# A change to a kernel

A Trainium2 kernel in raw Bass. Each change is traced through the code before it is run; then its result is given, and at the end why.

## The inputs

From the reference program:

~~~python
kernel_name = 'mk_seq_postln_d1_jaxref_r4_98ecc4'
~~~

The reference program's inputs, by name, type and shape:

~~~text
L0_attn_hidden: float32 [8, 512, 512]
L0_attn_time_decay: float32 [512]
L0_attn_time_first: float32 [512]
L0_attn_time_mix_key: float32 [1, 1, 512]
L0_attn_time_mix_value: float32 [1, 1, 512]
L0_attn_time_mix_receptance: float32 [1, 1, 512]
L0_attn_Wk: float32 [512, 512]
L0_attn_Wv: float32 [512, 512]
L0_attn_Wr: float32 [512, 512]
L0_attn_Wo: float32 [512, 512]
L0_ffn_router_w: float32 [8, 512]
L0_ffn_down_w: float32 [8, 16, 512]
L0_ffn_up_w: float32 [8, 512, 16]
~~~

## The kernel

This version passes the check below. Parts that the changes do not touch are left out, as marked.

~~~python
from contextlib import ExitStack
import concourse.bass as bass
from concourse import mybir
F32 = mybir.dt.float32
F32R = mybir.dt.float32r
ALU = mybir.AluOpType
ACT = mybir.ActivationFunctionType
AX = mybir.AxisListType
NB, T, H = 8, 512, 512
C = H // 128
NT = T // 128
E, I = 8, 16
EI = E * I
HD = EI + E
# ... lines 15 to 20 stand in the diff
        def sb(name, shape, dt=F32):
            return ctx.enter_context(nc.sbuf_tensor(name, shape, dt))
        def bank(name, n=1):
            return ctx.enter_context(nc.psum_tensor(name, [128, 512 * n], F32))
        def sem(name):
# ... lines 26 to 53 stand in the diff
        HS = sb("HS", [128, NT, HD])
        AGT = sb("AGT", [128, T])
        GS = sb("GS", [128, 3, NT * E])
        GM = sb("GM", [128, 3, NT])
        LN = [[sb(f"ST{i}", [128, NT, 6]), sb(f"MV{i}", [128, NT, 2]), sb(f"LV{i}", [128, NT]),
               sb(f"RS{i}", [128, NT]), sb(f"NM{i}", [128, NT])] for i in range(2)]
        PK, PR = bank("PK"), bank("PR")
        PV = [bank("PV0"), bank("PV1")]
        PY = bank("PY", 2)
        PX = [bank("PX0"), bank("PX1")]
        TD, TF, NTD, CC, NCC = (CST[:, i, :] for i in range(5))
# ... lines 65 to 73 stand in the diff
        SLOTS = range(U + 11)
        def unit(u):
            return 0 <= u < U
        def batch(b):
# ... lines 78 to 117 stand in the diff
                    store(b, n)
            for n in range(NT):
# ... lines 120 to 163 stand in the diff
                    eng.wait_ge(q["rw"], C * (b + 1))
                    eng.wait_ge(q["hc"], b)
                    if b == 0:
                        eng.wait_ge(q["wo"], 16)
                if n >= 2:
# ... lines 169 to 175 stand in the diff
                b, n = divmod(t, NT)
                if t == 0:
                    eng.wait_ge(q["idn"], 1)
                if n == 0:
                    eng.wait_ge(q["res2"], NT * b)
                if n >= 2:
                    eng.wait_ge(q["x1t"], t - 1)
                eng.wait_ge(q["nrm"], t + 1)
                for c in range(C):
                    last = eng.transpose(PX[t % 2][:, 128 * c:128 * c + 128],
                                         XN[b % 2][:, n, 128 * c:128 * c + 128], IDN[:, :])
                last.then_inc(q["tr"], 1)
            def hidden(t):
                b, n = divmod(t, NT)
                if t == 0:
                    eng.wait_ge(q["dr"], 16)
                if n == 0:
                    eng.wait_ge(q["res"], NT * (b + 1))
                eng.wait_ge(q["x1t"], t + 1)
                o = 512 * (n // 2) + HD * (n % 2)
                for c in range(C):
                    last = eng.matmul(PY[:, o:o + HD], X1T[:, c, 128 * n:128 * n + 128], DR[:, c, :],
                                      start=(c == 0), stop=(c == C - 1))
                last.then_inc(q["h"], 1)
            def ffn_turn(b):
                eng.wait_ge(q["agd"], b + 1)
                for n in range(NT):
                    last = eng.transpose(PX[0][:, 128 * n:128 * n + 128], S2[:, 128 * n:128 * n + 128],
                                         IDN[:, :])
                last.then_inc(q["agt"], 1)
            def ffn_up(t):
                b, n = divmod(t, NT)
                if t == 0:
                    eng.wait_ge(q["up"], 16)
                eng.wait_ge(q["agc"], b + 1)
                if n >= 2:
                    eng.wait_ge(q["res2"], t - 1)
                eng.matmul(PX[(n + 1) % 2][:, :], AGT[:, 128 * n:128 * n + 128], UP[:, :],
                           start=True, stop=True).then_inc(q["up_"], 1)
            for s in SLOTS:
                b, j = divmod(s, C)
                t1, t2, t3 = (NT * (b - i) for i in (1, 2, 3))
# ... lines 218 to 264 stand in the diff
                act("ex1", ex[:, 0:2, :], ex[:, 0:2, :], ACT.Exp, scale=-1.0)
                eng.wait_ge(q["rl"], 4 * u + 4)
                act("ex2", ex[:, 2:4, :], ex[:, 2:4, :], ACT.Exp, scale=-1.0)
            def receptance(u):
                eng.wait_ge(q["r"], u + 1)
                if u >= 2:
                    eng.wait_ge(q["q"], u - 1)
                act("ab", TT[u % 2][:, :], PR[:, :], ACT.Abs)
                if u >= 2:
                    eng.wait_ge(q["rw"], u - 1)
                act("n", NN[u % 2][:, :], PR[:, :], ACT.Relu, scale=-1.0)
                eng.wait_ge(q["ab"], u + 1)
                act("t", TT[u % 2][:, :], TT[u % 2][:, :], ACT.Exp, scale=-1.0)
            def log_g(u):
                eng.wait_ge(q["g"], u + 1)
                act("ln", TT[u % 2][:, :], TT[u % 2][:, :], ACT.Ln)
# ... lines 281 to 293 stand in the diff
                eng.wait_ge(q["ag" + x_], NT * (b + 1))
                act("lv" + x_, lv[:, :], mv[:, :, 1], ACT.Ln, bias=EPC)
                eng.wait_ge(q["lv" + x_], b + 1)
                act("rs" + x_, rs[:, :], lv[:, :], ACT.Exp, scale=-0.5)
            def normalise(b, k):
                x_ = "2" if k else ""
                _, _, _, rs, nm = LN[k]
                eng.wait_ge(q["nm" + x_], b + 1)
                for n in range(NT):
                    act("nrm" + x_, XN[b % 2][:, n, :], XN[b % 2][:, n, :], ACT.Identity,
                        bias=nm[:, n:n + 1], scale=rs[:, n:n + 1])
            def turned(t):
                b, n = divmod(t, NT)
                eng.wait_ge(q["tr"], t + 1)
                if n == 0:
                    eng.wait_ge(q["agt"], b)
                act("x1t", X1T[:, :, 128 * n:128 * n + 128],
                    PX[t % 2][:, :].rearrange("p (c t) -> p c t", c=C), ACT.Copy)
            def ffn_copy(b):
                eng.wait_ge(q["h"], NT * (b + 1))
                eng.wait_ge(q["agd"], b)
                act("hc", HS[:, :, :].rearrange("p (a n) h -> p a (n h)", a=2),
                    PY[:, :].rearrange("p (a h) -> p a h", a=2)[:, :, 0:2 * HD], ACT.Copy)
            def ffn_in(b):
# ... lines 318 to 321 left out
                act("sn", s2, hid, ACT.Relu, scale=-1.0)
                eng.wait_ge(q["sa"], b + 1)
                act("se", S1, S1, ACT.Exp, scale=-1.0)
# ... lines 325 to 327 left out
                act("sl", S1, S1, ACT.Ln, bias=ONE)
            def ffn_mid(b):
                eng.wait_ge(q["sq"], b + 1)
                act("sg", S1, S1, ACT.Exp, scale=-1.0)
            def ffn_out(b):
                eng.wait_ge(q["agt"], b + 1)
                eng.wait_ge(q["up_"], NT * b)
# ... lines 335 to 379 stand in the diff
        def _(eng):
            def scan_max(u):
                j = u % C
                eng.wait_ge(q["k"], u + 1)
                eng.wait_ge(q["w"], u)
                eng.tensor_tensor_scan(M[:, 1:T + 1], TD[:, j:j + 1].to_broadcast([128, T]), PK[:, :], NEG,
                                       ALU.add, ALU.max).then_inc(q["m"], 1)
# ... lines 387 to 458 stand in the diff
            def residual(t, k):
                x_ = "2" if k else ""
                b, n = divmod(t, NT)
# ... lines 462 to 468 stand in the diff
                    eng.wait_ge(q["up_"], t + 1)
                    y = PX[(n + 1) % 2][:, :]
                eng.tensor_tensor(xn, xn, y, ALU.add).then_inc(q["res" + x_], 1)
            def stats(t, k):
                x_ = "2" if k else ""
                b, n = divmod(t, NT)
                st, mv, *_ = LN[k]
                xn = XN[b % 2][:, n, :]
                eng.wait_ge(q["res" + x_], t + 1)
                eng.bn_stats(st[:, n, :], xn).then_inc(q["st" + x_], 1)
            def moments(t, k):
                x_ = "2" if k else ""
                b, n = divmod(t, NT)
                st, mv, *_ = LN[k]
                eng.wait_ge(q["st" + x_], t + 1)
                if n == 0:
                    eng.wait_ge(q["lv" + x_], b)
                eng.bn_aggr(mv[:, n, :], st[:, n, :]).then_inc(q["ag" + x_], 1)
            def offsets(b, k):
                x_ = "2" if k else ""
                _, mv, _, rs, nm = LN[k]
                eng.wait_ge(q["rs" + x_], b + 1)
                eng.wait_ge(q["nrm" + x_], NT * b)
                eng.scalar_tensor_tensor(out=nm[:, :], in0=mv[:, :, 0], scalar=-1.0, in1=rs[:, :],
                                         op0=ALU.mult, op1=ALU.mult).then_inc(q["nm" + x_], 1)
# ... lines 494 to 497 left out
            def gate_max(b):
# ... lines 499 to 501 left out
            def gate_less(b):
                lg = HS[:, :, EI:HD]
                eng.wait_ge(q["gm"], b + 1)
                eng.tensor_tensor(row(0), lg, over(GM[:, 0, :]), ALU.subtract).then_inc(q["gd"], 1)
            def gate_top(b):
                def pick(k):
                    return row(1).unsqueeze(k).to_broadcast([128, NT, E, E])
                gt, eq = (g.rearrange("p (n e f) -> p n e f", n=NT, e=E) for g in (GT, EQ))
                tri = TRI[:, :].rearrange("p (e f) -> p e f", e=E).unsqueeze(1).to_broadcast([128, NT, E, E])
                def total():
                    eng.wait_ge(q["gx"], b + 1)
                    eng.tensor_reduce(GM[:, 1, :], row(0), AX.X, ALU.add).then_inc(q["gs"], 1)
                def inverse():
                    eng.wait_ge(q["gs"], b + 1)
                    eng.reciprocal(GM[:, 2, :], GM[:, 1, :]).then_inc(q["gr"], 1)
                def weights():
                    eng.wait_ge(q["gr"], b + 1)
                    eng.tensor_tensor(row(1), row(0), over(GM[:, 2, :]), ALU.mult).then_inc(q["gw"], 1)
                def equal():
                    eng.wait_ge(q["gw"], b + 1)
                    eng.tensor_tensor(eq, pick(2), pick(3), ALU.is_equal).then_inc(q["ge"], 1)
                def greater():
                    eng.tensor_tensor(gt, pick(2), pick(3), ALU.is_gt).then_inc(q["gt"], 1)
                def earlier():
                    if b == 0:
                        eng.wait_ge(q["tri"], 16)
                    eng.wait_ge(q["ge"], b + 1)
                    eng.tensor_tensor(eq, eq, tri, ALU.mult).then_inc(q["gq"], 1)
                def ahead():
                    eng.wait_ge(q["gq"], b + 1)
                    eng.wait_ge(q["gt"], b + 1)
                    eng.tensor_tensor(GT, GT, EQ, ALU.add).then_inc(q["ga"], 1)
                def rank():
                    eng.wait_ge(q["ga"], b + 1)
                    eng.tensor_reduce(row(2), gt, AX.X, ALU.add).then_inc(q["gk"], 1)
                def top():
                    eng.wait_ge(q["gk"], b + 1)
                    eng.scalar_tensor_tensor(out=GS[:, 2, :], in0=GS[:, 2, :], scalar=2.0, in1=GS[:, 1, :],
                                             op0=ALU.is_lt, op1=ALU.mult).then_inc(q["gg"], 1)
                return [total, inverse, weights, equal, greater, earlier, ahead, rank, top]
            def silu_log(b):
                eng.wait_ge(q["sl"], b + 1)
                eng.wait_ge(q["sn"], b + 1)
                eng.tensor_tensor(S1, S1, S2, ALU.add).then_inc(q["sq"], 1)
            def silu(b):
                s1 = S1.rearrange("p (n h) -> p n h", n=NT)
                eng.wait_ge(q["sg"], b + 1)
                eng.tensor_tensor(s1, s1, HS[:, :, 0:EI], ALU.mult).then_inc(q["sh"], 1)
            def silu_gate(b):
                eng.wait_ge(q["sh"], b + 1)
                eng.wait_ge(q["gg"], b + 1)
                a = S1.rearrange("p (n i) -> p n i", i=I)
                o = S2.rearrange("p (n i) -> p n i", i=I)
                eng.tensor_tensor(o, a, GS[:, 2, :].unsqueeze(2).to_broadcast([128, NT * E, I]), ALU.mult)\
                   .then_inc(q["agd"], 1)
            def slot(s):
                b, j = divmod(s, C)
                t1, t2, t3 = (NT * (b - i) for i in (1, 2, 3))
# ... lines 560 to 642 stand in the diff
        @block.gpsimd
# ... lines 644 to 689 stand in the diff
                    denominator(s - 1)
                if j == 3 and batch(b + 1):
                    lows(b + 1, 1)
def kernel(L0_attn_hidden, L0_attn_time_decay, L0_attn_time_first, L0_attn_time_mix_key,
           L0_attn_time_mix_value, L0_attn_time_mix_receptance, L0_attn_Wk, L0_attn_Wv, L0_attn_Wr,
           L0_attn_Wo, L0_ffn_router_w, L0_ffn_down_w, L0_ffn_up_w):
    import numpy as np
    import concourse.bacc as bacc
    from concourse.bass_utils import run_bass_kernel_spmd
# ... lines 699 to 702 left out
    down = np.asarray(L0_ffn_down_w).reshape(EI, H)
    arrays = {
        "x": x,
        "xt": np.ascontiguousarray(x.transpose(0, 2, 1)),
        "vec": np.ascontiguousarray(np.stack(rows).transpose(2, 0, 1)),
        "wk": np.ascontiguousarray(L0_attn_Wk),
        "wv": np.ascontiguousarray(L0_attn_Wv),
        "wr": np.ascontiguousarray(L0_attn_Wr),
        "wo": np.ascontiguousarray(L0_attn_Wo),
        "dr": np.ascontiguousarray(np.concatenate([down, np.asarray(L0_ffn_router_w)]).T),
        "up": np.ascontiguousarray(np.asarray(L0_ffn_up_w).transpose(0, 2, 1).reshape(EI, H)),
        "tri": np.broadcast_to(np.tril(np.ones((E, E), np.float32), -1).reshape(1, E * E), (128, E * E)).copy(),
# ... lines 715 to 718 left out
    out = nc.dram_tensor("out_0", (NB, T, H), F32, kind="ExternalOutput").ap()
# ... lines 720 to 722 left out
~~~

## The check

Each version is built for the chip and then run in the instruction-level simulator with its race detector on. The run must end, and the outputs must be finite and agree with the reference within bounds. A version can fail by a data race, a semaphore race, a deadlock, NaN or inf, wrong values, a read of memory that it has not written, or a refusal by the build. The simulator fills memory that was never written with NaN and refuses most reads of bytes that still belong to an earlier tile.

## Change 1, to the kernel above

~~~diff
--- before.py
+++ after.py
@@ -15,6 +15,8 @@
 U = NB * C
 NEG = -1e38
 EPS = 1e-5
+NKT = 3
+NRW = 7
 TABLES = "natural_log_exp_and_others"
 def rwkv_moe_postln(nc, x, xt, vec, wk, wv, wr, wo, dr, up, tri, out):
     with ExitStack() as ctx:
@@ -26,28 +28,27 @@
             return ctx.enter_context(nc.semaphore(name))
         WKH, WKL = sb("WKH", [128, C, H], F32R), sb("WKL", [128, C, H], F32R)
         WVH, WVL = sb("WVH", [128, C, H], F32R), sb("WVL", [128, C, H], F32R)
-        WR, WO = sb("WR", [128, C, H]), sb("WO", [128, C, H])
+        WRH, WRL = sb("WRH", [128, C, H], F32R), sb("WRL", [128, C, H], F32R)
+        WO = sb("WO", [128, C, H])
         DR = sb("DR", [128, C, HD])
         UP = sb("UP", [128, H])
         IDN = sb("IDN", [128, 128])
         TRI = sb("TRI", [128, E * E])
         VEC = sb("VEC", [128, 5, C])
         CST = sb("CST", [128, 6, C])
-        XT = [sb(f"XT{i}", [128, C, T + 1]) for i in range(2)]
+        XT = sb("XT", [128, C, T + 1])
         XN = [sb(f"XN{i}", [128, NT, H]) for i in range(2)]
         D = sb("D", [128, C, T])
-        KT = [sb(f"KT{i}", [128, T]) for i in range(2)]
+        KT = [sb(f"KT{i}", [128, T]) for i in range(NKT)]
         KH, KL = sb("KH", [128, C, T], F32R), sb("KL", [128, C, T], F32R)
         VH, VL = sb("VH", [128, C, T], F32R), sb("VL", [128, C, T], F32R)
-        REC = sb("REC", [128, C, T])
+        RH, RL = sb("RH", [128, C, T], F32R), sb("RL", [128, C, T], F32R)
         M = sb("M", [128, T + 1])
-        W = [sb(f"W{i}", [128, T]) for i in range(2)]
         EX = [sb(f"EX{i}", [128, 4, T]) for i in range(2)]
-        NUM = [sb(f"NUM{i}", [128, T + 1]) for i in range(2)]
-        DEN = [sb(f"DEN{i}", [128, T + 1]) for i in range(2)]
+        NUM, DEN = sb("NUM", [128, T + 1]), sb("DEN", [128, T + 1])
         TT = [sb(f"TT{i}", [128, T]) for i in range(2)]
         NN = [sb(f"NN{i}", [128, T]) for i in range(2)]
-        RW = [sb(f"RW{i}", [128, C, T]) for i in range(2)]
+        RW = [sb(f"RW{i}", [128, T]) for i in range(NRW)]
         X1T = sb("X1T", [128, C, T])
         S1, S2 = X1T[:, 0, :], X1T[:, 1, :]
         GT, EQ = X1T[:, 2, 0:256], X1T[:, 2, 256:512]
@@ -65,9 +66,9 @@
         ONE, EPC = CST[:, 5, 0:1], CST[:, 5, 1:2]
         def sems(names):
             return {n: sem("s_" + n) for n in names.split()}
-        q = sems("vec wst0 wst1 wr wo dr up tri out0 out1 out2 out3 xt0 xt1 xn0 xn1 xn2 xn3 "
-                 "cst cm idn etd td cc hw lw z0 "
-                 "d kt hi lo rec k v r m w rl ex1 ex2 den p dd num a bb c e ab n t g ln q f rw "
+        q = sems("vec ws0 ws1 ws2 wo dr up tri out0 out1 out2 out3 xt0 xt1 xt2 xt3 xn0 xn1 xn2 xn3 xm0 xm1 xm2 xm3 "
+                 "cst cm idn etd td cc hw lw z0 z1 "
+                 "d kt hi lo k v r m w rl ex1 ex2 den p dd num a bb c e ab n t g ln q f rw "
                  "wo_ res st ag lv rs nm nrm tr x1t h hc gx gm gd gr gs gw gt ge gq ga gk gg "
                  "sa se sl sn sq sg sh agd agt agc up_ res2 st2 ag2 lv2 rs2 nm2 nrm2")
         block = ctx.enter_context(nc.Block())
@@ -78,40 +79,44 @@
             return 0 <= b < NB
         @block.sync
         def _(eng):
-            def load_xt(b):
-                if b >= 2:
-                    eng.wait_ge(q["rec"], C * (b - 1))
-                eng.dma_start(XT[b % 2][:, :, 1:T + 1], xt[b].rearrange("(c p) t -> p c t", p=128))\
-                   .then_inc(q[f"xt{b % 2}"], 16)
+            def load_xt(b, c):
+                if b:
+                    eng.wait_ge(q["kt"], 3 * C * (b - 1) + 2 * C + c + 1)
+                eng.dma_start(XT[:, c, 1:T + 1], xt[b, 128 * c:128 * c + 128, :]).then_inc(q[f"xt{c}"], 16)
             def load_xn(b, n):
                 if b >= 2:
                     eng.wait_ge(q[f"out{n}"], 16 * (b - 1))
-                eng.dma_start(XN[b % 2][:, n, :], x[b, 128 * n:128 * n + 128, :]).then_inc(q[f"xn{n}"], 16)
+                eng.dma_start(XN[b % 2][:, n, :], x[b, 128 * n:128 * n + 128, :])\
+                   .then_inc(q[f"x{'nm'[b % 2]}{n}"], 16)
             def store(b, n):
                 eng.wait_ge(q["nrm2"], NT * b + n + 1)
                 eng.dma_start(out[b, 128 * n:128 * n + 128, :], XN[b % 2][:, n, :]).then_inc(q[f"out{n}"], 16)
             def load_w(dst, src, s):
                 eng.dma_start(dst[:, :, :], src.rearrange("(c p) n -> p c n", p=128)).then_inc(q[s], 16)
             eng.dma_start(VEC[:, :, :], vec).then_inc(q["vec"], 16)
-            load_xt(0)
-            load_w(RW[0], wk, "wst0")
-            load_w(RW[1], wv, "wst1")
-            load_w(WR, wr, "wr")
-            load_xt(1)
+            load_xt(0, 0)
+            load_xt(0, 1)
+            load_w(X1T, wk, "ws0")
+            load_xt(0, 2)
+            load_xt(0, 3)
+            load_w(XN[0], wv, "ws1")
+            load_w(XN[1], wr, "ws2")
             load_w(WO, wo, "wo")
             load_w(DR, dr, "dr")
             eng.dma_start(UP[:, :], up).then_inc(q["up"], 16)
             eng.dma_start(TRI[:, :], tri).then_inc(q["tri"], 16)
-            for b in range(2):
-                for n in range(NT):
-                    load_xn(b, n)
             for b in range(NB):
-                if b + 2 < NB:
-                    load_xt(b + 2)
+                if b == 0:
+                    for n in range(NT):
+                        for i in range(2):
+                            eng.wait_ge(q["lw"], i + 2)
+                            load_xn(i, n)
+                if b + 1 < NB:
+                    for c in range(C):
+                        load_xt(b + 1, c)
                 if b >= 2:
                     for n in range(NT):
                         store(b - 2, n)
-                    for n in range(NT):
                         load_xn(b, n)
             for b in (NB - 2, NB - 1):
                 for n in range(NT):
@@ -120,44 +125,35 @@
                 eng.wait_ge(q[f"out{n}"], 16 * NB)
         @block.tensor
         def _(eng):
-            def split(dst, ah, al, bh, bl, j):
+            def split(dst, weights, high, low, u, which):
+                b, j = divmod(u, C)
                 o = slice(128 * j, 128 * j + 128)
-                terms = [(ah, bh), (al, bh), (ah, bl)]
-                for i, (w_, m_) in enumerate(terms):
-                    for c in range(C):
-                        last = eng.matmul(dst[:, :], w_[:, c, o], m_[:, c, :],
-                                          start=(i == 0 and c == 0), stop=(i == 2 and c == C - 1))
+                wh, wl = weights
+                if u == 0:
+                    eng.wait_ge(q["hw"], which + 1)
+                if j == 0:
+                    eng.wait_ge(q["hi"], C * (3 * b + which + 1))
+                for c in range(C):
+                    eng.matmul(dst[:, :], wh[:, c, o], high[:, c, :], start=(c == 0), stop=False)
+                if u == 0:
+                    eng.wait_ge(q["lw"], which + 1)
+                for c in range(C):
+                    eng.matmul(dst[:, :], wl[:, c, o], high[:, c, :], start=False, stop=False)
+                if j == 0:
+                    eng.wait_ge(q["lo"], C * (3 * b + which + 1))
+                for c in range(C):
+                    last = eng.matmul(dst[:, :], wh[:, c, o], low[:, c, :], start=False, stop=(c == C - 1))
                 return last
             def key(u):
-                b, j = divmod(u, C)
-                if u == 0:
-                    eng.wait_ge(q["hw"], 1)
-                    eng.wait_ge(q["lw"], 1)
-                if j == 0:
-                    eng.wait_ge(q["lo"], 8 * b + C)
-                eng.wait_ge(q["w"], u)
-                split(PK, WKH, WKL, KH, KL, j).then_inc(q["k"], 1)
+                eng.wait_ge(q["rl"], 4 * u)
+                split(PK, (WKH, WKL), KH, KL, u, 0).then_inc(q["k"], 1)
             def value(u):
-                b, j = divmod(u, C)
-                if u == 0:
-                    eng.wait_ge(q["hw"], 2)
-                    eng.wait_ge(q["lw"], 2)
-                if j == 0:
-                    eng.wait_ge(q["lo"], 8 * b + 2 * C)
                 if u >= 2:
-                    eng.wait_ge(q["p"], u - 1)
-                split(PV[u % 2], WVH, WVL, VH, VL, j).then_inc(q["v"], 1)
+                    eng.wait_ge(q["c"], u - 1)
+                split(PV[u % 2], (WVH, WVL), VH, VL, u, 1).then_inc(q["v"], 1)
             def rec(u):
-                b, j = divmod(u, C)
-                if u == 0:
-                    eng.wait_ge(q["wr"], 16)
-                if j == 0:
-                    eng.wait_ge(q["rec"], C * (b + 1))
                 eng.wait_ge(q["n"], u)
-                for c in range(C):
-                    last = eng.matmul(PR[:, :], WR[:, c, 128 * j:128 * j + 128], REC[:, c, :],
-                                      start=(c == 0), stop=(c == C - 1))
-                last.then_inc(q["r"], 1)
+                split(PR, (WRH, WRL), RH, RL, u, 2).then_inc(q["r"], 1)
             def project(t):
                 b, n = divmod(t, NT)
                 if n == 0:
@@ -169,7 +165,7 @@
                     eng.wait_ge(q["res"], t - 1)
                 for c in range(C):
                     last = eng.matmul(PY[:, 512 * (t % 2):512 * (t % 2) + 512],
-                                      RW[b % 2][:, c, 128 * n:128 * n + 128], WO[:, c, :],
+                                      RW[(C * b + c) % NRW][:, 128 * n:128 * n + 128], WO[:, c, :],
                                       start=(c == 0), stop=(c == C - 1))
                 last.then_inc(q["wo_"], 1)
             def turn(t):
@@ -218,47 +214,52 @@
                 one, two, three = (batch(b - i) for i in (1, 2, 3))
                 if unit(s):
                     key(s)
+                if j == 2 and one:
+                    project(t1)
+                if j == 3 and one:
+                    project(t1 + 2)
                 if j == 0 and three:
-                    ffn_turn(b - 3)
-                if j in (2, 3) and one:
-                    project(t1 + 2 * (j - 2))
+                    ffn_up(t3 + 2)
                 if unit(s):
                     value(s)
+                if j == 2 and one:
+                    project(t1 + 1)
+                if j == 3 and two:
+                    ffn_turn(b - 2)
                 if j == 0 and three:
-                    ffn_up(t3)
-                    ffn_up(t3 + 1)
+                    ffn_up(t3 + 3)
+                if j == 0 and two:
+                    project(t2 + 3)
+                if unit(s):
+                    rec(s)
                 if j == 1 and two:
                     turn(t2)
                     turn(t2 + 1)
-                if j in (2, 3) and one:
-                    project(t1 + 2 * (j - 2) + 1)
-                if unit(s):
-                    rec(s)
-                if j == 0 and three:
-                    ffn_up(t3 + 2)
-                    ffn_up(t3 + 3)
-                if j == 1 and two:
                     turn(t2 + 2)
+                    hidden(t2)
                     turn(t2 + 3)
-                    for n in range(NT):
+                    for n in range(1, NT):
                         hidden(t2 + n)
+                if j == 3 and two:
+                    ffn_up(t2)
+                    ffn_up(t2 + 1)
         @block.scalar
         def _(eng):
             eng.preload_act_table_set(TABLES)
             def act(s, *a, **k):
                 eng.activation(*a, **k).then_inc(q[s], 1)
             def decay_gates(u):
-                j, w, ex = u % C, W[u % 2], EX[u % 2]
+                j, w, ex = u % C, PK[:, :], EX[u % 2]
                 eng.wait_ge(q["w"], u + 1)
                 if u >= 2:
-                    eng.wait_ge(q["c"], u - 1)
-                    eng.wait_ge(q["e"], u - 1)
+                    eng.wait_ge(q["a"], u - 1)
+                    eng.wait_ge(q["g"], u - 1)
                 if u == 0:
                     eng.wait_ge(q["cc"], 2)
-                act("rl", ex[:, 0, :], w[:, :], ACT.Relu, bias=NCC[:, j:j + 1])
-                act("rl", ex[:, 1, :], w[:, :], ACT.Relu, bias=CC[:, j:j + 1], scale=-1.0)
-                act("rl", ex[:, 2, :], w[:, :], ACT.Relu)
-                act("rl", ex[:, 3, :], w[:, :], ACT.Relu, scale=-1.0)
+                act("rl", ex[:, 0, :], w, ACT.Relu, bias=NCC[:, j:j + 1])
+                act("rl", ex[:, 1, :], w, ACT.Relu, bias=CC[:, j:j + 1], scale=-1.0)
+                act("rl", ex[:, 2, :], w, ACT.Relu)
+                act("rl", ex[:, 3, :], w, ACT.Relu, scale=-1.0)
             def decay_exps(u):
                 ex = EX[u % 2]
                 eng.wait_ge(q["rl"], 4 * u + 2)
@@ -281,13 +282,14 @@
             def factor(u):
                 eng.wait_ge(q["q"], u + 1)
                 act("f", NN[u % 2][:, :], NN[u % 2][:, :], ACT.Exp, scale=-1.0)
-            def highs(b, val):
-                for c in range(C):
-                    i = 8 * b + C * val + c
+            def highs(b, which):
+                dst, free = ((KH, "k"), (VH, "v"), (RH, "r"))[which]
+                for c in range(C):
+                    i = C * (3 * b + which) + c
                     eng.wait_ge(q["kt"], i + 1)
                     if c == 0:
-                        eng.wait_ge(q["v" if val else "k"], C * b)
-                    act("hi", (VH if val else KH)[:, c, :], KT[i % 2][:, :], ACT.Copy)
+                        eng.wait_ge(q[free], C * b)
+                    act("hi", dst[:, c, :], KT[i % NKT][:, :], ACT.Copy)
             def rstd(b, k):
                 x_ = "2" if k else ""
                 _, mv, lv, rs, _ = LN[k]
@@ -335,45 +337,45 @@
                 act("agc", AGT[:, :], PX[0][:, :], ACT.Copy)
             eng.wait_ge(q["vec"], 16)
             act("etd", NTD, VEC[:, 0, :], ACT.Exp)
-            eng.wait_ge(q["wst0"], 16)
-            act("hw", WKH[:, :, :], RW[0][:, :, :], ACT.Copy)
-            highs(0, 0)
-            eng.wait_ge(q["wst1"], 16)
-            act("hw", WVH[:, :, :], RW[1][:, :, :], ACT.Copy)
-            highs(0, 1)
+            for i, (stage, high) in enumerate(((X1T, WKH), (XN[0], WVH), (XN[1], WRH))):
+                eng.wait_ge(q[f"ws{i}"], 16)
+                act("hw", high[:, :, :], stage[:, :, :], ACT.Copy)
+                highs(0, i)
             for s in SLOTS:
                 b, j = divmod(s, C)
                 one, two, three = (batch(b - i) for i in (1, 2, 3))
                 if unit(s - 2):
                     log_g(s - 2)
-                if j == 1 and two:
-                    normalise(b - 2, 0)
                 if unit(s - 1):
                     receptance(s - 1)
                 if unit(s - 2):
                     factor(s - 2)
-                if j == 0 and three:
-                    ffn_out(b - 3)
+                if j == 0 and b and batch(b):
+                    highs(b, 2)
                 if j == 2 and two:
+                    ffn_copy(b - 2)
                     ffn_in(b - 2)
+                if j == 1 and two:
+                    rstd(b - 2, 0)
                 if unit(s):
                     decay_gates(s)
                 if j == 3 and batch(b + 1):
                     highs(b + 1, 0)
                 if unit(s):
                     decay_exps(s)
-                if j == 0 and two:
-                    rstd(b - 2, 0)
+                if j == 1 and two:
+                    normalise(b - 2, 0)
                 if j == 1 and three:
                     rstd(b - 3, 1)
                 if j == 1 and two:
                     for n in range(NT):
                         turned(NT * (b - 2) + n)
-                    ffn_copy(b - 2)
                 if j == 2 and two:
                     ffn_mid(b - 2)
                 if j == 2 and three:
                     normalise(b - 3, 1)
+                if j == 3 and two:
+                    ffn_out(b - 2)
                 if j == 3 and batch(b + 1):
                     highs(b + 1, 1)
         @block.vector
@@ -387,72 +389,61 @@
             def lead(u):
                 j = u % C
                 eng.wait_ge(q["m"], u + 1)
-                if u >= 2:
-                    eng.wait_ge(q["rl"], 4 * (u - 1))
-                    eng.wait_ge(q["c"], u - 1)
-                eng.scalar_tensor_tensor(out=W[u % 2][:, :], in0=PK[:, :], scalar=VEC[:, 1, j:j + 1],
+                eng.scalar_tensor_tensor(out=PK[:, :], in0=PK[:, :], scalar=VEC[:, 1, j:j + 1],
                                          in1=M[:, 0:T], op0=ALU.add, op1=ALU.subtract).then_inc(q["w"], 1)
             def scan_den(u):
-                ex, den = EX[u % 2], DEN[u % 2]
+                ex = EX[u % 2]
                 eng.wait_ge(q["ex1"], u + 1)
-                eng.tensor_tensor_scan(den[:, 1:T + 1], ex[:, 0, :], ex[:, 1, :], 0.0, ALU.mult, ALU.add)\
+                eng.wait_ge(q["e"], u)
+                eng.tensor_tensor_scan(DEN[:, 1:T + 1], ex[:, 0, :], ex[:, 1, :], 0.0, ALU.mult, ALU.add)\
                    .then_inc(q["den"], 1)
-            def value_now(u):
-                eng.wait_ge(q["v"], u + 1)
-                eng.wait_ge(q["ex2"], u + 1)
-                eng.tensor_tensor(W[u % 2][:, :], EX[u % 2][:, 3, :], PV[u % 2][:, :], ALU.mult)\
-                   .then_inc(q["bb"], 1)
             def value_kept(u):
                 ex = EX[u % 2]
+                eng.wait_ge(q["v"], u + 1)
                 eng.wait_ge(q["den"], u + 1)
                 eng.tensor_tensor(ex[:, 1, :], ex[:, 1, :], PV[u % 2][:, :], ALU.mult).then_inc(q["p"], 1)
+            def value_now(u):
+                pv = PV[u % 2]
+                eng.wait_ge(q["ex2"], u + 1)
+                eng.tensor_tensor(pv[:, :], EX[u % 2][:, 3, :], pv[:, :], ALU.mult).then_inc(q["bb"], 1)
             def past_den(u):
-                den = DEN[u % 2]
-                eng.tensor_tensor(den[:, 0:T], EX[u % 2][:, 2, :], den[:, 0:T], ALU.mult).then_inc(q["dd"], 1)
+                eng.wait_ge(q["den"], u + 1)
+                eng.wait_ge(q["ex2"], u + 1)
+                eng.tensor_tensor(DEN[:, 0:T], EX[u % 2][:, 2, :], DEN[:, 0:T], ALU.mult).then_inc(q["dd"], 1)
             def scan_num(u):
                 ex = EX[u % 2]
+                eng.wait_ge(q["rw"], u)
+                eng.memset(NUM[:, 0:1], 0.0).then_inc(q["z1"], 1)
                 eng.wait_ge(q["p"], u + 1)
-                eng.tensor_tensor_scan(NUM[u % 2][:, 1:T + 1], ex[:, 0, :], ex[:, 1, :], 0.0, ALU.mult, ALU.add)\
+                eng.tensor_tensor_scan(NUM[:, 1:T + 1], ex[:, 0, :], ex[:, 1, :], 0.0, ALU.mult, ALU.add)\
                    .then_inc(q["num"], 1)
             def past_num(u):
-                num = NUM[u % 2]
                 eng.wait_ge(q["num"], u + 1)
-                eng.tensor_tensor(num[:, 0:T], EX[u % 2][:, 2, :], num[:, 0:T], ALU.mult).then_inc(q["a"], 1)
+                eng.wait_ge(q["z1"], u + 1)
+                eng.tensor_tensor(NUM[:, 0:T], EX[u % 2][:, 2, :], NUM[:, 0:T], ALU.mult).then_inc(q["a"], 1)
             def numerator(u):
-                num = NUM[u % 2]
                 eng.wait_ge(q["a"], u + 1)
                 eng.wait_ge(q["bb"], u + 1)
-                eng.tensor_tensor(num[:, 0:T], num[:, 0:T], W[u % 2][:, :], ALU.add).then_inc(q["c"], 1)
+                eng.tensor_tensor(NUM[:, 0:T], NUM[:, 0:T], PV[u % 2][:, :], ALU.add).then_inc(q["c"], 1)
             def gate(u):
                 eng.wait_ge(q["e"], u + 1)
                 eng.wait_ge(q["t"], u + 1)
-                eng.scalar_tensor_tensor(out=TT[u % 2][:, :], in0=TT[u % 2][:, :], scalar=1.0,
-                                         in1=DEN[u % 2][:, 0:T], op0=ALU.add, op1=ALU.mult)\
-                   .then_inc(q["g"], 1)
+                eng.scalar_tensor_tensor(out=TT[u % 2][:, :], in0=TT[u % 2][:, :], scalar=1.0, in1=EX[u % 2][:, 3, :],
+                                         op0=ALU.add, op1=ALU.mult).then_inc(q["g"], 1)
             def weigh(u):
                 b, j = divmod(u, C)
                 eng.wait_ge(q["f"], u + 1)
                 eng.wait_ge(q["c"], u + 1)
-                if j == 0 and b >= 2:
-                    eng.wait_ge(q["wo_"], NT * (b - 1))
-                if u == 0:
-                    eng.wait_ge(q["lw"], 2)
-                eng.tensor_tensor(RW[b % 2][:, j, :], NUM[u % 2][:, 0:T], NN[u % 2][:, :], ALU.mult)\
-                   .then_inc(q["rw"], 1)
+                if u >= NRW:
+                    eng.wait_ge(q["wo_"], NT * ((u - NRW) // C + 1))
+                eng.tensor_tensor(RW[u % NRW][:, :], NUM[:, 0:T], NN[u % 2][:, :], ALU.mult).then_inc(q["rw"], 1)
             def mix(b, which, c):
-                i = 8 * b + C * which + c
+                i = C * (3 * b + which) + c
                 eng.wait_ge(q["d"], C * b + c + 1)
-                if which < 2:
-                    if i >= 2:
-                        eng.wait_ge(q["lo"], i - 1)
-                    dst, s = KT[i % 2][:, :], "kt"
-                else:
-                    if c == 0:
-                        eng.wait_ge(q["r"], C * b)
-                    dst, s = REC[:, c, :], "rec"
-                eng.scalar_tensor_tensor(out=dst, in0=D[:, c, :], scalar=VEC[:, 2 + which, c:c + 1],
-                                         in1=XT[b % 2][:, c, 0:T], op0=ALU.mult, op1=ALU.add)\
-                   .then_inc(q[s], 1)
+                if i >= NKT:
+                    eng.wait_ge(q["lo"], i - NKT + 1)
+                eng.scalar_tensor_tensor(out=KT[i % NKT][:, :], in0=D[:, c, :], scalar=VEC[:, 2 + which, c:c + 1],
+                                         in1=XT[:, c, 0:T], op0=ALU.mult, op1=ALU.add).then_inc(q["kt"], 1)
             def mixes(b, which):
                 for c in range(C):
                     mix(b, which, c)
@@ -462,7 +453,7 @@
                 st, mv, *_ = LN[k]
                 xn = XN[b % 2][:, n, :]
                 if k == 0:
-                    eng.wait_ge(q[f"xn{n}"], 16 * (b + 1))
+                    eng.wait_ge(q[f"x{'nm'[b % 2]}{n}"], 16 * (b // 2 + 1))
                     eng.wait_ge(q["wo_"], t + 1)
                     y = PY[:, 512 * (t % 2):512 * (t % 2) + 512]
                 else:
@@ -560,83 +551,83 @@
                 one, two, three, new = batch(b - 1), batch(b - 2), batch(b - 3), batch(b + 1)
                 first, early, late, last = [], [], [], []
                 if j == 0:
-                    if two:
-                        first += [(residual, t2 + 2, 0), (residual, t2 + 3, 0)]
                     if b and batch(b):
                         first += [(mix, b, 2, c) for c in range(C)]
                     if two:
-                        early += [(stats, t2 + 2, 0), (stats, t2 + 3, 0), (moments, t2 + 2, 0), (moments, t2 + 3, 0)]
+                        early += [(residual, t2 + 2, 0), (stats, t2, 0), (stats, t2 + 1, 0), (stats, t2 + 2, 0)]
                     if three:
-                        late += [(residual, t3, 1), (residual, t3 + 1, 1)]
                         last += [(residual, t3 + 2, 1), (residual, t3 + 3, 1)]
+                    if two:
+                        last += [(moments, t2 + n, 0) for n in range(3)]
                 if j == 1:
                     if two:
-                        first += [(offsets, b - 2, 0)]
+                        first += [(residual, t2 + 3, 0), (stats, t2 + 3, 0)]
                     if three:
-                        first += [(stats, t3 + n, 1) for n in range(NT)]
-                        early += [(moments, t3 + n, 1) for n in range(NT)]
-                        last += [(offsets, b - 3, 1)]
-                if j == 2 and two:
-                    first += [(gate_max, b - 2), (gate_less, b - 2)]
-                    early += [(f,) for f in gate_top(b - 2)]
-                    late += [(silu_log, b - 2), (silu, b - 2)]
-                    last += [(silu_gate, b - 2)]
+                        first += [(stats, t3, 1), (stats, t3 + 1, 1)]
+                    if two:
+                        first += [(moments, t2 + 3, 0)]
+                        early += [(offsets, b - 2, 0)]
+                    if three:
+                        late += [(stats, t3 + 2, 1), (stats, t3 + 3, 1)]
+                        last += [(moments, t3 + n, 1) for n in range(NT)] + [(offsets, b - 3, 1)]
+                if j == 2:
+                    if two:
+                        first += [(gate_max, b - 2), (gate_less, b - 2)]
+                        early += [(f,) for f in gate_top(b - 2)]
+                        late += [(silu_log, b - 2), (silu, b - 2)]
+                        last += [(silu_gate, b - 2)]
+                    if one:
+                        last += [(residual, t1, 0), (residual, t1 + 1, 0)]
                 if j == 3:
-                    if one:
-                        first += [(residual, t1, 0), (residual, t1 + 1, 0)]
                     if new:
                         early += [(mix, b + 1, 0, c) for c in range(C)]
-                        last += [(mix, b + 1, 1, c) for c in range(C)]
-                    if one:
-                        last += [(stats, t1, 0), (stats, t1 + 1, 0), (moments, t1, 0), (moments, t1 + 1, 0)]
-                now = unit(s)
-                old = [(f, s - 1) for f in (scan_den, value_now, value_kept, past_den, scan_num)] if unit(s - 1) else []
-                keep = len(first) - (1 if j == 3 or (j == 0 and b) else 0)
-                yield from first[:keep]
+                        late += [(mix, b + 1, 1, c) for c in range(2)]
+                        last += [(mix, b + 1, 1, c) for c in range(2, C)]
+                    if two:
+                        last += [(residual, t2, 1), (residual, t2 + 1, 1)]
+                now, old = unit(s), unit(s - 1)
+                yield from first
                 if now:
                     yield scan_max, s
-                yield from first[keep:]
-                if now:
                     yield lead, s
-                if j == 2:
-                    for n in range(max(len(old), len(early))):
-                        yield from early[n:n + 1]
-                        yield from old[n:n + 1]
-                else:
+                if j == 3 or j == 0:
                     yield from early
-                    yield from old
+                    early = []
+                steps = [(f, s - 1) for f in (scan_den, value_kept, value_now, past_den)] if old else []
                 if unit(s - 2):
-                    yield weigh, s - 2
-                elif late:
-                    yield late.pop(0)
-                if unit(s - 1):
+                    steps.append((weigh, s - 2))
+                if old:
+                    steps += [(scan_num, s - 1)]
+                for n in range(max(len(steps), len(early))):
+                    yield from steps[n:n + 1]
+                    yield from early[n:n + 1]
+                yield from late[:1]
+                if old:
                     yield past_num, s - 1
-                yield from late
-                if unit(s - 1):
+                yield from late[1:]
+                if old:
                     yield numerator, s - 1
                 yield from last[:1]
-                if unit(s - 1):
+                if old:
                     yield gate, s - 1
                 yield from last[1:]
             eng.memset(M[:, 0:1], NEG).then_inc(q["z0"], 1)
-            for i in range(2):
-                eng.memset(NUM[i][:, 0:1], 0.0).then_inc(q["z0"], 1)
-                eng.memset(DEN[i][:, 0:1], 0.0).then_inc(q["z0"], 1)
+            eng.memset(DEN[:, 0:1], 0.0).then_inc(q["z0"], 1)
             eng.memset(ONE, 1.0).then_inc(q["z0"], 1)
             eng.memset(EPC, EPS).then_inc(q["z0"], 1)
-            eng.wait_ge(q["z0"], 7)
+            eng.wait_ge(q["z0"], 4)
             eng.wait_ge(q["etd"], 1)
             eng.tensor_scalar(TD, NTD, -1.0, None, ALU.mult).then_inc(q["td"], 1)
             eng.wait_ge(q["td"], 1)
             eng.tensor_tensor(CC, TD, VEC[:, 1, :], ALU.add).then_inc(q["cc"], 1)
             eng.wait_ge(q["cc"], 1)
             eng.tensor_scalar(NCC, CC, -1.0, None, ALU.mult).then_inc(q["cc"], 1)
-            mixes(0, 0)
-            for i, (h, l) in enumerate(((WKH, WKL), (WVH, WVL))):
+            stages = ((X1T, WKH, WKL), (XN[0], WVH, WVL), (XN[1], WRH, WRL))
+            for i, (stage, high, low) in enumerate(stages):
+                mixes(0, i)
                 eng.wait_ge(q["hw"], i + 1)
-                eng.tensor_tensor(l[:, :, :], RW[i][:, :, :], h[:, :, :].bitcast(F32), ALU.subtract)\
+                eng.tensor_tensor(low[:, :, :], stage[:, :, :], high[:, :, :].bitcast(F32), ALU.subtract)\
                    .then_inc(q["lw"], 1)
-                mixes(0, i + 1)
             for s in SLOTS:
                 for f, *a in slot(s):
                     f(*a)
@@ -644,46 +635,47 @@
         def _(eng):
             def difference(b, c):
                 if b == 0 and c == 0:
-                    eng.wait_ge(q["cm"], 2)
-                if c == 0:
-                    eng.wait_ge(q[f"xt{b % 2}"], 16 * (b // 2 + 1))
-                    eng.wait_ge(q["rec"], C * b)
-                eng.tensor_tensor(D[:, c, :], XT[b % 2][:, c, 1:T + 1], XT[b % 2][:, c, 0:T], ALU.subtract)\
-                   .then_inc(q["d"], 1)
-            def lows(b, val):
-                hi, lo = (VH, VL) if val else (KH, KL)
-                for c in range(C):
-                    i = 8 * b + C * val + c
+                    eng.wait_ge(q["cm"], 1)
+                eng.wait_ge(q[f"xt{c}"], 16 * (b + 1))
+                if b:
+                    eng.wait_ge(q["kt"], 3 * C * (b - 1) + 2 * C + c + 1)
+                eng.tensor_tensor(D[:, c, :], XT[:, c, 1:T + 1], XT[:, c, 0:T], ALU.subtract).then_inc(q["d"], 1)
+            def lows(b, which):
+                hi, lo = ((KH, KL), (VH, VL), (RH, RL))[which]
+                for c in range(C):
+                    i = C * (3 * b + which) + c
                     eng.wait_ge(q["hi"], i + 1)
-                    eng.tensor_tensor(lo[:, c, :], KT[i % 2][:, :], hi[:, c, :].bitcast(F32), ALU.subtract)\
+                    eng.tensor_tensor(lo[:, c, :], KT[i % NKT][:, :], hi[:, c, :].bitcast(F32), ALU.subtract)\
                        .then_inc(q["lo"], 1)
             def denominator(u):
                 eng.wait_ge(q["dd"], u + 1)
                 eng.wait_ge(q["ex2"], u + 1)
-                eng.tensor_tensor(DEN[u % 2][:, 0:T], DEN[u % 2][:, 0:T], EX[u % 2][:, 3, :], ALU.add)\
-                   .then_inc(q["e"], 1)
+                eng.wait_ge(q["bb"], u + 1)
+                e2 = EX[u % 2][:, 3, :]
+                eng.tensor_tensor(e2, DEN[:, 0:T], e2, ALU.add).then_inc(q["e"], 1)
             def exponent(u):
                 eng.wait_ge(q["ln"], u + 1)
                 eng.wait_ge(q["n"], u + 1)
                 eng.tensor_tensor(NN[u % 2][:, :], TT[u % 2][:, :], NN[u % 2][:, :], ALU.add)\
                    .then_inc(q["q"], 1)
-            for i in range(2):
-                eng.memset(XT[i][:, :, 0:1], 0.0).then_inc(q["cm"], 1)
+            eng.memset(XT[:, :, 0:1], 0.0).then_inc(q["cm"], 1)
             for c in range(C):
                 difference(0, c)
-            lows(0, 0)
-            lows(0, 1)
+            for i in range(3):
+                lows(0, i)
             eng.memset(IDN[:, :], 0.0).then_inc(q["cm"], 1)
-            eng.wait_ge(q["cm"], 3)
+            eng.wait_ge(q["cm"], 2)
             eng.affine_select(out=IDN[:, :], in_=IDN[:, :], compare_op=ALU.not_equal, fill=1.0, base=0,
                               pattern=[[-1, 128]], channel_multiplier=1).then_inc(q["idn"], 1)
             for s in SLOTS:
                 b, j = divmod(s, C)
                 if unit(s - 2):
                     exponent(s - 2)
-                if j < 3 and batch(b + 1):
-                    for c in ((0, 1), (2,), (3,))[j]:
-                        difference(b + 1, c)
+                if j == 0 and b and batch(b):
+                    lows(b, 2)
+                if j in (1, 2) and batch(b + 1):
+                    difference(b + 1, 2 * j - 2)
+                    difference(b + 1, 2 * j - 1)
                 if j == 3 and batch(b + 1):
                     lows(b + 1, 0)
                 if unit(s - 1):
~~~

### Trace

1. The hunks in order.
 - Constants: `NKT = 3`, `NRW = 7`.
 - Buffers: `WRH/WRL`, `RH/RL` added; `WR`, `REC`, `W` removed; `XT`, `NUM`, `DEN` single; `KT` three slots; `RW` seven [128, T] slots.
 - Semaphores: `ws0..2`, `xt2`, `xt3`, `xm0..3`, `z1` added; `rec`, `wr`, `wst*` gone.
 - Sync: `load_xt(b, c)` per chunk, staging in `X1T`, `XN[0]`, `XN[1]`, and a new batch loop that loads `b + 1` instead of `b + 2`.
 - Tensor: `split` carries waits; `rec` becomes a split product; project, turn, hidden and ffn calls move.
 - Scalar: gates read PK; three `highs`; LN and FFN calls move.
 - Vector: `lead` in place in PK, `value_now` in place in PV, NUM column zeroed per unit, `RW` ring, `mix` through KT only, new slot lists.
 - GpSimd: `difference` waits per chunk, three `lows`, `denominator` writes `EX[..][3]`.

2. Space, in bytes per partition. Six split weights 49152, WO 8192, DR 2176, UP 2048, IDN 512, TRI 256, VEC 80, CST 96: 62512. XT 8208, XN 16384, D 8192, KT 6144: 101440. Six high/low inputs 49152: 150592. M 2052, EX 16384, NUM and DEN 4104, TT 4096, NN 4096: 181324. RW 14336, X1T 8192, HS 2176, AGT 2048, GS 384, GM 48, LN 352: 208860. The Trainium skill's SBUF page gives about 208 KiB, 212992. It fits by about 4,000, and the sum before the change was about the same. PSUM stays at eight banks.

3. Staging. Can `load_xn` overwrite weights still being read? XN[0] waits `lw` 2 and XN[1] waits `lw` 3; each `lw` follows its `hw`, so both readers are done. X1T is first rewritten by `turned(0)`, behind `tr`, behind Tensor's earlier `lw` 1 wait. Closed.

4. KT ring. `mix` index i waits `lo >= i - 2`, so slot i % 3 is free of `lows(i - 3)`, itself after `hi`. Batch 1, `which` 1: i = 16, 17, 18 need lo 14, 15, 16, all supplied by `lows(1, 0)`; i = 19 needs 17, supplied by `lows(1, 1)` after `denominator(2)`. The i = 19 mix is in `last` after gate(2). No cycle. For batch 1, `which` 2, slot 4, Scalar reaches `highs(1, 2)` after `factor(2)`, which needs nothing from Vector slot 4.

5. Single NUM and DEN. `scan_num(u)` waits `rw >= u`, and `steps` puts `weigh(s-2)` before `scan_num(s-1)`, giving rw = s-1. The NUM zero is awaited by `z1` in `past_num`. `scan_den(u)` waits `e >= u`, the GpSimd read of DEN. DEN column 0 stays 0 times a finite gate. Closed.

6. PK, PV, EX. `key(u)` waits `rl >= 4u`, the four reads of the in-place PK. `value(u)` waits `c >= u-1`, the last PV read. `decay_gates` waits `a` and `g` of u-2; `g` follows `e`, which follows `dd` and `bb`. `value_now` has one PSUM input and an fp32 output, legal by the Trainium skill's PSUM page. Closed.

7. RW ring. `weigh(7)` at slot 9 waits `wo_ >= 4`; `project(3)` runs in Tensor slot 8. `weigh(11)` at slot 13 waits 8; `project(7)` runs in slot 12. `project` reads `RW[(4b + c) % 7]`, the same index as the write. Closed.

8. XT, now single. `load_xt(b, c)` waits `kt >= 12(b-1) + 8 + c + 1`, the last mix reading that chunk, and `mix` follows `difference` through `d`. No overwrite race. The remaining question is whether the loads are issued in time on the sync queue, since a wait there holds everything behind it.

9. The sync loop by hand. b = 0: XN loads, `load_xt(1, c)`. b = 1: `load_xt(2, c)`. b = 2: `load_xt(3, c)`, then `store(0, n)` and `load_xn(2, n)` for n = 0..3. b = 3: `load_xt(4, c)`, then `store(1, n)`. So `load_xt(4, 0)` stands behind `store(0, 0)`, which has `eng.wait_ge(q["nrm2"], NT * b + n + 1)`, that is nrm2 >= 1, up to 4 for n = 3. Before the change `load_xt(b + 2)` put batch 4's load ahead of these stores.

10. Who needs `load_xt(4, 0)`? GpSimd: `if j in (1, 2) and batch(b + 1): difference(b + 1, 2 * j - 2)`. At s = 13, b = 3, j = 1: `difference(4, 0)` waits `xt0 >= 16 * 5 = 80`. Earlier loads 0 to 3 supply 64. GpSimd stops there, and `denominator(12)` stands behind it in slot 13. Count `e` is therefore 12.

11. Who produces nrm2? Scalar: `if j == 2 and three: normalise(b - 3, 1)`, first at s = 14 (b = 3, batch 0). It waits `nm2 >= 1`, from `offsets(0, 1)`. On Vector this is in the j = 1 branch under `three`, first at s = 13: `last += [(moments, t3 + n, 1) for n in range(NT)] + [(offsets, b - 3, 1)]`. The slot yields `last[:1]`, then `gate(12)`, then `last[1:]`. `gate(12)` has `eng.wait_ge(q["e"], u + 1)`, e >= 13. It stops, and offsets(0, 1) lies behind it.

12. Can any other path break this? Even with `nm2` present, Scalar in slot 14 starts with `log_g(12)`, waiting `g >= 13`, which comes from the same `gate(12)`. It stands before `normalise(0, 1)`. The only increments of `nrm2` are in `normalise(.., 1)`, and batch 0 is the first. The cycle is closed: sync waits nrm2, Scalar waits g, Vector waits e, GpSimd waits xt0, and sync holds the load of xt0.

13. Does the same cycle bite earlier? `difference(3, 0)` at slot 9 needs `load_xt(3, 0)`, issued before any store, with `kt >= 21` from `mix(1, 2, 0)` at slot 4. Fine. `load_xn(2, 0)`, needed by `residual(8, 0)` in Vector slot 14 `last`, would wait for slot 14's normalise, which needs only `silu_log` ahead of it on Vector; no cycle there. The first stop is slot 13.

14. Remaining moves. `project(4)` in slot 10 waits `hc >= 1`; `ffn_copy(0)` stands early in Scalar slot 10 and needs only `h` from slot 9. `ffn_turn(0)` at slot 11 follows `agd` from Vector slot 10. The parity names `xn`/`xm` count `16 * (b // 2 + 1)`, matching one load per two batches. No earlier fault shows.

15. Weighing: the printed waits form a cycle at slot 13 that does not depend on timing. Races checked before it close. The forecast is a hang after roughly thirteen slots, with batch 4's `xt` load stuck behind batch 0's stores.

Verdict before the run: it deadlocks (chance of passing: 3 in 100).

### Result

The version deadlocked.

~~~text
DeadlockException: Deadlock detected!
simulate(): machine quiescent with 7 timeline(s) still parked — deadlock:
  Core 0: DVE waits for PL, PL waits for SP, SP waits for ACT, ACT waits for DVE.
  Core 0: DVE is stuck at I-4161 (EventSemaphore, just before kernel.py:431): s_e (Sem153) is 12 and must be >= 13. PL I-5782 (TensorTensor, kernel.py:655) would add 1, but comes 5 instructions after I-5774, where PL is stuck; 19 more instructions would add to it.
  Core 0: PL is stuck at I-5774 (EventSemaphore, just before kernel.py:642): s_xt0 (Sem112) is 64 and must be >= 80. SP I-121 (DMACopy, kernel.py:85) would add 16, but comes 8 instructions after I-105, where SP is stuck; 3 more instructions would add to it.
  Core 0: SP is stuck at I-105 (DMACopy, kernel.py:93): s_nrm2 (Sem203) is 0 and must be >= 1. ACT I-2689 (Activation, kernel.py:250) would add 1, but comes 28 instructions after I-2640, where ACT is stuck; 31 more instructions would add to it.
  Core 0: ACT is stuck at I-2640 (Activation, kernel.py:250): s_ag2 (Sem199) is 1 and must be >= 4. DVE I-4164 (BNStatsAggregate, kernel.py:477) would add 1, but comes 2 instructions after I-4161, where DVE is stuck; 30 more instructions would add to it.
  Core 0: PE is stuck at I-943 (EventSemaphore, just before kernel.py:181): s_x1t (Sem171) is 4 and must be >= 5. ACT I-2645 (Activation, kernel.py:250) would add 1, but comes 3 instructions after I-2640, where ACT is stuck; 27 more instructions would add to it.
~~~

## Trying a fix

Step 12 of the trace closes this cycle. The message matches it: DVE needs s_e 13, PL needs s_xt0 80, SP is held at s_nrm2 0. ACT stops at s_ag2 1 of 4, in `rstd(0, 1)`, one slot before step 12 has it.

~~~diff
--- before.py
+++ after.py
@@ -112,7 +112,7 @@
                             eng.wait_ge(q["lw"], i + 2)
                             load_xn(i, n)
-                if b + 1 < NB:
+                for a in range(1 if b == 0 else b + 2, min(b + 3, NB)):
                     for c in range(C):
-                        load_xt(b + 1, c)
+                        load_xt(a, c)
                 if b >= 2:
                     for n in range(NT):
~~~

Sync now issues batch 4's `load_xt` before `store(0, n)`. Its `kt` waits, 45 to 48, are met by mixes at Vector slot 12. Later, `load_xt(5, c)` waits for slot 16, after batch 0's stores and `load_xn(2, n)` can finish around slot 14. Each of batches 1 to 7 is still loaded once, and no space is added. The risk is a race or a left-out wait beyond slot 13 that the hang hid; by the printed waits none shows. Chance of passing: 85 in 100.

The patched version passed the check.

The run confirms the cure: with batch 4's load ahead of batch 0's stores, the check passes; the patched version was not run on a chip. The single XT and its `kt` waits stay, and no overlap is given up. Running the stores one turn later would mend the same order only if the `load_xn` calls moved with them, since `load_xn(2, n)` waits for `store(0, n)`, and the work of the last turn would then have to follow the loop. The forecast's waits of 45 to 48 are right.

## Why change 1 failed

Work queued behind an unmet wait cannot supply that wait. The rule comes from the code and the message: each engine's queue is held by its first unmet wait.

Before the change, `load_xt(b + 2)` stood ahead of `store(b - 2, n)` in each turn of the sync loop that had both, so batch 4's load of `xt` stood ahead of batch 0's stores. The change issues it one turn later, behind them.

A chip would hang too: these are unsatisfiable semaphore waits, which the Trainium skill's page on debugging hangs lists as a cause.

The trace in hindsight. The forecast was right. Steps 9 to 11 decided it.

Step 12 is false in "Scalar waits g": Scalar stops earlier, in slot 13's `rstd(0, 1)`, and never reaches `log_g(12)`.

Step 13 is false in "with `kt >= 21` from `mix(1, 2, 0)` at slot 4": that is `load_xt(2, 0)`. `load_xt(3, 0)` waits 12 * 2 + 8 + 1 = 33, from `mix(2, 2, 0)` at slot 8, still in time.

Step 13 is also false in "needs only `silu_log`": Scalar's slot 14 also waits `w >= 15` from `lead(14)` and `g >= 13` from `gate(12)`.

The first run does not test the race closures beyond slot 13. The patched version ran all the slots, and its pass bears out those closures in the simulator.

To carry over. When a change moves loads on an in-order DMA queue that also waits to store, list for each load the waits now ahead of it. Follow each through the engines' slot order to see whether its producer stands behind the load's own consumer.
